# A change to a kernel

A Trainium2 kernel in raw Bass. Each change is traced through the code before it is run; then its result is given, and at the end why.

## The inputs

From the reference program:

~~~python
kernel_name = 'mk_flamingo_gated_d1_seqx_r4_98ec34'
~~~

The reference program's inputs, by name, type and shape:

~~~text
x: float32 [4, 512, 512]
ctx_512: float32 [4, 512, 128]
g_xattn: float32 [1]
g_ffn: float32 [1]
L0_xattn_Wq: float32 [128, 128]
L0_xattn_Wk: float32 [128, 128]
L0_xattn_gamma_raw: float32 []
L0_ffn_router_w: float32 [512, 8]
L0_ffn_gate_up_w: float32 [8, 512, 512]
L0_ffn_down_w: float32 [8, 256, 512]
L0_ffn_shared_gate_w: float32 [512, 256]
L0_ffn_shared_up_w: float32 [512, 256]
L0_ffn_shared_down_w: float32 [256, 512]
~~~

## The kernel

This version passes the check below. Parts that the changes do not touch are left out, as marked.

~~~python
from contextlib import ExitStack
import concourse.bass as bass
from concourse import mybir
F32 = mybir.dt.float32
F16 = mybir.dt.float16
BF16 = mybir.dt.bfloat16
I32 = mybir.dt.int32
U32 = mybir.dt.uint32
U8 = mybir.dt.uint8
I8 = mybir.dt.int8
ALU = mybir.AluOpType
ACT = mybir.ActivationFunctionType
AX_X = mybir.AxisListType.X
P = 128
EPS = 1e-5
TOP_K_RATIO = 0.3
HEADS = 4
BIG = 1e30
COUNTS = 5
Z_START = 0.52
def flamingo_gated_block(nc, x, ctx_in, g_xattn, g_ffn, wq, wk, gamma_raw, router_w, gate_up_w, down_w,
                         sh_gate_w, sh_up_w, sh_down_w, out):
    B, N, D = x.shape
    C = ctx_in.shape[2]
    E, _, F2 = gate_up_w.shape
    I = F2 // 2
    T = B * N
    RT = N // P
    GRP = P // RT
    DC = D // P
    IC = I // P
    CAP = T // P
    COLS = E * CAP
    MT = 2 * T // P + E - 1
    ROW = D + E
    SCALE = 1.0 / (float(C // HEADS) ** 0.5 * HEADS)
    KTH = max(1, int(N * TOP_K_RATIO))
    WIN = 8
    AIM = KTH - WIN / 2 - 0.5
    SHARE = (2, 1, 1, 1)
    DENS = N * 0.348
    SAMPLE = N // 2
    OWN = 2
    STRIDES = (1.1, 0.7, 0.6, 0.3)
    XG = 4
    assert C == P and N == D == 512 and COLS == P and F2 == 512 and RT == 4 and B == 4
    EARLY = -(-(2 * 2 * N - E * (P - 1)) // P)
    PLAN = ((0, EARLY), (EARLY, MT))
    assert EARLY == 9 and MT == 39
    PARTS = ((0, 0, 2), (0, 2, 4), (1, 0, 4), (2, 0, 4), (3, 0, 4))
    def part_of(b, i):
        return [n for n, (bb, lo, hi) in enumerate(PARTS) if b == bb and lo <= i < hi][0]
    JOBS = ([("S", n) for n in range(2 * RT)] + [("M", t) for t in range(4)]
            + [("S", n) for n in range(2 * RT, 3 * RT)] + [("M", t) for t in range(4, 7)]
            + [("S", n) for n in range(3 * RT, 4 * RT)] + [("M", t) for t in range(7, MT)])
    NJ = len(JOBS)
    def is_m(j):
        return JOBS[j][0] == "M"
    def m_count(j):
        return sum(1 for kind, _ in JOBS[:j] if kind == "M")
    def x_slot(j):
        kind, n = JOBS[j]
        return n % RT if kind == "S" else 2 + n % 2
    def job_of(kind, n):
        return JOBS.index((kind, n))
    def s_count_like(j):
        return sum(1 for k in range(j) if JOBS[k][0] == "S" and k % 2 == j % 2)
    def shared_before(j):
        last = [n for kind, n in JOBS[:j] if kind == "S"]
        return last[-1] if last and j - job_of("S", last[-1]) <= RT else None
# ... lines 71 to 73 left out
    x2_rows = nc.dram_tensor("x2_rows", (T + P, ROW), F32).ap()
    with ExitStack() as stack:
        def sb(name, shape, dt=F32):
            return stack.enter_context(nc.sbuf_tensor(name, shape, dt))
        def sem(name):
            return stack.enter_context(nc.semaphore(name))
        w_gu = sb("w_gu", [P, E * DC * F2])
        w_dn = sb("w_dn", [P, E * IC * D])
# ... lines 82 to 84 left out
        sim = sb("sim", [P, B, RT, N])
        tmp = sb("tmp", [P, RT, N])
        ge_words = sb("ge_words", [P, N])
        junk = sb("junk", [P, RT - min(SHARE), N], I8)
        xs = sb("xs", [P, 2, RT, D])
        x2 = sb("x2", [P, RT, D])
        xT = sb("xT", [P, RT, DC, P])
        xg = sb("xg", [P, XG, ROW])
        y_sb = sb("y_sb", [P, 2, D])
        silu = sb("silu", [P, I])
        h = sb("h", [P, I])
        hT = sb("hT", [P, 2, IC, P])
# ... lines 97 to 141 left out
        msumx = sb("msumx", [P, COLS], BF16)
        tab_f = sb("tab_f", [P, P])
        unused = sb("unused", [P, MT - EARLY])
        col_v = sb("col_v", [P, 4])
        el_b = sb("el_b", [P, 1], BF16)
        place = sb("place", [P, MT - EARLY])
        part_i = sb("part_i", [P, 3], I32)
        cols = sb("cols", [P, 8])
        part, r_of, e_of, thr_col, spare = cols[:, 0:1], cols[:, 1:2], cols[:, 2:3], cols[:, 3:5], cols[:, 5:6]
        idx = sb("idx", [P, MT], I32)
        etab = sb("etab", [1, MT], I32)
        oh_e = sb("oh_e", [P, MT, E], BF16)
        p_t = sb("p_t", [P, XG])
        p_junk = sb("p_junk", [P, XG, E])
        ident = sb("ident", [P, P])
        upper = sb("upper", [P, P], BF16)
        ones = sb("ones", [P, P], BF16)
        iota = sb("iota", [P, P])
        iota8 = iota[:, 0:E]
        iota_h = sb("iota_h", [P, P], F16)
        f_b = [stack.enter_context(nc.psum_tensor(f"front{n}", [P, 512], F32)) for n in range(2)]
        x_b = stack.enter_context(nc.psum_tensor("turned_x", [P, 512], F32))
        h_b = stack.enter_context(nc.psum_tensor("turned_h", [P, 512], F32))
        y_b = [stack.enter_context(nc.psum_tensor(f"down{n}", [P, 512], F32)) for n in range(2)]
        g_b = [stack.enter_context(nc.psum_tensor(f"gate_up{n}", [P, 512], F32)) for n in range(2)]
# ... lines 167 to 174 left out
        in_slot = tmp[:, 2, :].bitcast(F16).rearrange("p (n r) -> p n r", r=P)
        in_col = tmp[:, 3, :].bitcast(F16).rearrange("p (n c) -> p n c", c=COLS)
        zeros = xg[:, 0, :]
        ge = ge_words[:, :].bitcast(U8).rearrange("p (i n) -> p i n", i=RT)
        def sim_bank(n):
            if n < 2 * RT:
                return (f_b[0], f_b[1], y_b[0], y_b[1], g_b[0], g_b[1], f_b[0], f_b[1])[n]
            if n < 3 * RT:
                return (y_b[0], y_b[1], g_b[0], g_b[1])[n % RT]
            return x_b
        def rank_bank(b):
            return (x_b if b == 0 else f_b[0])[:, 0:RT * E]
# ... lines 187 to 192 left out
        exw_in = sem("exw_in")
# ... lines 194 to 229 left out
        at_ps = sem("at_ps")
# ... lines 231 to 238 left out
        x2t_ps = sem("x2t_ps")
# ... lines 240 to 257 left out
        place_ready = sem("place_ready")
        table_ps = sem("table_ps")
        table_used = sem("table_used")
        idx_ps = sem("idx_ps")
        plan_ready = sem("plan_ready")
        gu_ps = sem("gu_ps")
        silu_ready = sem("silu_ready")
        h_ready = sem("h_ready")
        ht_ps = sem("ht_ps")
        ht_done = sem("ht_done")
        y_ps = sem("y_ps")
        y_done = sem("y_done")
# ... lines 270 to 274 left out
        rows_out = [sem(f"rows_out_{b}") for b in range(B)]
        payload_out = [sem(f"payload_out_{b}") for b in range(B)]
        base_out = [sem(f"base_out_{b}") for b in range(B)]
# ... lines 278 to 286 left out
            def load_ctx(b):
                sp.dma_start(ctx_sb[:, b], ctx_v[b]).then_inc(ctx_loaded[b], 16)
# ... lines 289 to 374 left out
        def _(pool):
            steps = [0]
            G = nc.gpsimd
            def link(ins):
                steps[0] += 1
                ins.then_inc(pool_step, 1)
                pool.wait_ge(pool_step, steps[0])
# ... lines 382 to 397 left out
            def root_of_rows(b):
                pool.wait_ge(ln_in, b + 1)
                G.tensor_tensor(lnout[:, b % 2], lnin[:, b % 2], half[:, 1], ALU.pow).then_inc(ln_out, 1)
# ... lines 401 to 407 left out
            def shared(j):
                n = JOBS[j][1]
                pool.wait_ge(y_done, j + 1)
                pool.wait_ge(base_out[n // RT], 16)
                G.dma_start(out_v[n // RT][:, n % RT], y_sb[:, j % 2], accum_op=ALU.add).then_inc(shared_out[j % 2], 16)
            def gather(t):
                if t == 0:
                    pool.wait_ge(plan_ready, 1)
                    for b in range(2):
                        pool.wait_ge(rows_out[b], 16)
                        pool.wait_ge(payload_out[b], 16)
                    pool.wait_ge(dummy_out, 32)
                if t == EARLY:
                    pool.wait_ge(plan_ready, 2)
                    for b in range(2, B):
                        pool.wait_ge(rows_out[b], 16)
                        pool.wait_ge(payload_out[b], 16)
                if t >= XG:
                    pool.wait_ge(xt_ps, t - XG + 1)
                    pool.wait_ge(p_ready, t - XG + 1)
                G.indirect_dma_start(out=xg[:, t % XG, :], out_offset=None,
                                     in_=x2_rows[0:2 * N, :] if t < EARLY else x2_rows[:, :],
                                     in_offset=bass.IndirectOffsetOnAxis(ap=idx[:, t:t + 1], axis=0)
                                     ).then_inc(gathered[t % XG], 16)
            def scatter(t):
                j = job_of("M", t)
                pool.wait_ge(y_done, j + 1)
                if t == 0:
                    for m in range(2):
                        pool.wait_ge(shared_out[m], 16 * RT)
                else:
                    pool.wait_ge(scattered, 16 * t)
                if t == EARLY:
                    for m in range(2):
                        pool.wait_ge(shared_out[m], 16 * 2 * RT)
                G.indirect_dma_start(out=out[0:2 * N, :] if t < EARLY else out[:, :],
                                     out_offset=bass.IndirectOffsetOnAxis(ap=idx[:, t:t + 1], axis=0),
                                     in_=y_sb[:, j % 2, :], in_offset=None, compute_op=ALU.add
                                     ).then_inc(scattered, 16)
            root_of_rows(0)
# ... lines 448 to 490 left out
            shared(20)
            shared(21)
            shared(22)
            for t in range(7, MT - 6):
                if t + XG < MT:
                    gather(t + XG)
                scatter(t)
            gather(37)
            gather(38)
            scatter(33)
            scatter(34)
            scatter(35)
            scatter(36)
            scatter(37)
            scatter(38)
        @block.scalar
        def _(act):
            A = nc.scalar
            values, logits = [0], [0]
            def turned_ctx(b):
                act.wait_ge(ctxT_ps, b + 1)
                A.copy(ctxT[b], x_b[:, :]).then_inc(ctxT_ready, 1)
            def turned_q(b):
                act.wait_ge(qT_ps, b + 1)
                A.copy(qT[b], h_b[:, :]).then_inc(qT_ready, 1)
            def sim_of(b, i):
                n = RT * b + i
# ... lines 518 to 578 left out
            def silu_of(j):
                act.wait_ge(gu_ps, j + 1)
                if j:
                    act.wait_ge(h_ready, j)
                if is_m(j):
                    t = JOBS[j][1]
                    act.wait_ge(p_ready, t + 1)
                    A.activation(silu[:, :], g_b[j % 2][:, 0:I], ACT.Silu,
                                 scale=p_t[:, t % XG:t % XG + 1]).then_inc(silu_ready, 1)
                else:
                    A.activation(silu[:, :], g_b[j % 2][:, 0:I], ACT.Silu).then_inc(silu_ready, 1)
            def turned_h(j):
                act.wait_ge(ht_ps, m_count(j) + 1)
                if j >= 2:
                    act.wait_ge(y_ps, j - 1)
                A.copy(hT[:, j % 2], h_b[:, 0:I].rearrange("p (c t) -> p c t", c=IC)).then_inc(ht_done, 1)
            def turned_rows(t):
                j = job_of("M", t)
                act.wait_ge(xt_ps, t + 1)
                act.wait_ge(gu_ps, slot_uses_before(j))
                before = shared_before(j)
                if before is not None:
                    act.wait_ge(logitT_ps, before // RT + 1)
                A.copy(xT[:, x_slot(j)], x_b[:, :].rearrange("p (c t) -> p c t", c=DC)).then_inc(xt_done, 1)
            def y_of(j):
                act.wait_ge(y_ps, j + 1)
                if j >= 2:
                    if is_m(j - 2):
                        act.wait_ge(scattered, 16 * m_count(j - 1))
                    else:
                        act.wait_ge(shared_out[j % 2], 16 * s_count_like(j))
                A.activation(y_sb[:, j % 2], y_b[j % 2][:, :], ACT.Copy, scale=gates[:, 1:2]).then_inc(y_done, 1)
            act.dma_start(wqk[:, 0], wq).then_inc(wqk_in, 16)
            act.dma_start(wqk[:, 1], wk).then_inc(wqk_in, 16)
            act.wait_ge(scal_in, 48)
            A.activation(scal_t[0:1, 3:4], scal[0:1, 0:1], ACT.Silu)
            A.activation(scal_t[0:1, 0:2], scal[0:1, 0:2], ACT.Tanh)
            A.activation(scal_t[0:1, 2:3], scal[0:1, 2:3], ACT.Tanh, scale=0.5).then_inc(scal_ready, 1)
            act.wait_ge(gates_bc, 1)
            A.copy(gates[:, 0:3], g_b[1][:, 0:3]).then_inc(gates_ready, 1)
            turned_ctx(0)
            turned_q(0)
# ... lines 621 to 766 left out
            y_of(18)
            silu_of(20)
            turned_rows(7)
            turned_rows(8)
            silu_of(21)
            y_of(19)
            silu_of(22)
            silu_of(23)
            silu_of(24)
            turned_rows(9)
            y_of(20)
            y_of(21)
            turned_rows(10)
            turned_h(23)
            y_of(22)
            turned_h(24)
            silu_of(25)
            silu_of(26)
            y_of(23)
            turned_h(25)
            y_of(24)
            turned_rows(11)
            turned_h(26)
            y_of(25)
            for j in range(27, NJ - 6):
                silu_of(j)
                if j + 1 < NJ:
                    turned_rows(JOBS[j + 1][1])
                y_of(j - 1)
                turned_h(j)
            silu_of(49)
            turned_rows(34)
            y_of(48)
            turned_h(49)
            silu_of(50)
            turned_rows(35)
            y_of(49)
            turned_h(50)
            silu_of(51)
            turned_rows(36)
            y_of(50)
            turned_h(51)
            silu_of(52)
            turned_rows(37)
            y_of(51)
            turned_h(52)
            silu_of(53)
            y_of(52)
            turned_h(53)
            turned_rows(38)
            y_of(53)
            silu_of(54)
            turned_h(54)
            y_of(54)
        @block.tensor
        def _(pe):
            TE = nc.tensor
# ... lines 824 to 891 left out
            def table(b):
                pe.wait_ge(slot_oh, b + 1)
                for n in range(2 * RT):
                    mm = TE.matmul(f_b[0][:, 0:P], in_col[:, n], in_slot[:, n], start=(n == 0), stop=(n == 2 * RT - 1))
                mm.then_inc(table_ps, 1)
            def count_pairs(g):
                pe.wait_ge(msum_ready, g + 1)
                TE.matmul(f_b[1][:, 0:1], msumx[:, :], ones[:, 0:1], start=True, stop=True).then_inc(n_ps, 1)
            def order_columns(g):
                pe.wait_ge(elig_ready, g + 1)
                TE.matmul(f_b[1][:, 0:1], upper[:, :], el_b[:, :], start=True, stop=True).then_inc(pos_ps, 1)
            def name_rows(g):
                lo, hi = PLAN[g]
                pe.wait_ge(place_ready, g + 1)
                pe.wait_ge(table_used, 2 * g + 2)
                TE.matmul(f_b[1][:, 0:hi - lo], tab_f[:, :], place[:, 0:hi - lo], start=True, stop=True)
                TE.matmul(f_b[1][:, 64:64 + hi - lo], e_of.to_broadcast([P, P]), place[:, 0:hi - lo], start=True,
                          stop=True).then_inc(idx_ps, 1)
            experts = {}
            def load_expert(t):
                if t == 0:
                    pe.wait_ge(plan_ready, 1)
                if t == EARLY:
                    pe.wait_ge(plan_ready, 2)
                experts[t] = pe.value_load(etab[0:1, t:t + 1], min_val=0, max_val=E - 1)
            def turn_rows(t):
                load_expert(t)
                pe.wait_ge(gathered[t % XG], 16 * (t // XG + 1))
                if t:
                    pe.wait_ge(xt_done, t)
                for c in range(DC):
                    mm = TE.transpose(x_b[:, c * P:(c + 1) * P], xg[:, t % XG, c * P:(c + 1) * P], ident[:, :])
                mm.then_inc(xt_ps, 1)
            def up(j):
                kind, n = JOBS[j]
                if j >= 2:
                    pe.wait_ge(h_ready, j - 1)
                if kind == "S":
                    pe.wait_ge(x2t_done, n + 1)
                    if n == 0:
                        pe.wait_ge(shw_in, 48)
                else:
                    pe.wait_ge(xt_done, n + 1)
                    if n == 0:
                        pe.wait_ge(exw_in, 2 * 16 * E)
                if kind == "S":
                    for f in range(F2 // P):
                        for c in range(DC):
                            mm = TE.matmul(g_b[j % 2][:, f * P:(f + 1) * P], w_shgu[:, c, f * P:(f + 1) * P],
                                           xT[:, x_slot(j), c], start=(c == 0), stop=(c == DC - 1))
                else:
                    for c in range(DC):
                        mm = TE.matmul(g_b[j % 2][:, :], xT[:, x_slot(j), c],
                                       w_gu[:, bass.ds(experts[n] * (DC * F2) + c * F2, F2)], start=(c == 0),
                                       stop=(c == DC - 1))
                mm.then_inc(gu_ps, 1)
            def turn_h(j):
                pe.wait_ge(h_ready, j + 1)
                if m_count(j):
                    pe.wait_ge(ht_done, m_count(j))
                for c in range(IC):
                    mm = TE.transpose(h_b[:, c * P:(c + 1) * P], h[:, c * P:(c + 1) * P], ident[:, :])
                mm.then_inc(ht_ps, 1)
            def down(j):
                kind, n = JOBS[j]
                if kind == "S":
                    pe.wait_ge(h_ready, j + 1)
                else:
                    pe.wait_ge(ht_done, m_count(j) + 1)
                if j >= 2:
                    pe.wait_ge(y_done, j - 1)
                for c in range(IC):
                    if kind == "S":
                        w = w_shdn[:, c, :]
                    else:
                        w = w_dn[:, bass.ds(experts[n] * (IC * D) + c * D, D)]
                    mm = TE.matmul(y_b[j % 2][:, :], hT[:, j % 2, c], w, start=(c == 0), stop=(c == IC - 1))
                mm.then_inc(y_ps, 1)
            warm(0, 7)
            turn_ctx(0)
# ... lines 972 to 1163 left out
            order_columns(1)
            pe.wait_ge(rank_used, 4)
            table(3)
            turn_rows(7)
            name_rows(1)
            down(19)
            turn_rows(8)
            down(20)
            up(23)
            up(24)
            turn_rows(9)
            down(21)
            up(25)
            turn_h(23)
            turn_rows(10)
            down(22)
            up(26)
            turn_h(24)
            down(23)
            turn_h(25)
            down(24)
            turn_rows(11)
            turn_h(26)
            down(25)
            for j in range(27, NJ - 6):
                up(j)
                if j + 1 < NJ:
                    turn_rows(JOBS[j + 1][1])
                down(j - 1)
                turn_h(j)
            up(49)
            turn_rows(34)
            down(48)
            turn_h(49)
            up(50)
            turn_rows(35)
            down(49)
            turn_h(50)
            up(51)
            turn_rows(36)
            down(50)
            turn_h(51)
            up(52)
            turn_rows(37)
            down(51)
            turn_h(52)
            up(53)
            down(52)
            turn_h(53)
            turn_rows(38)
            down(53)
            up(54)
            turn_h(54)
            down(54)
        @block.vector
        def _(dve):
            steps = [0]
            tables = [0]
            V = nc.vector
            def link(ins):
                steps[0] += 1
                ins.then_inc(vector_step, 1)
                dve.wait_ge(vector_step, steps[0])
            def columns():
# ... lines 1228 to 1230 left out
                link(V.tensor_copy(r_of, part_i[:, 2:3]))
                V.tensor_copy(e_of, part_i[:, 1:2])
                V.tensor_scalar(thr_col[:, 0:1], r_of, float(P), float(P), ALU.mult, ALU.add)
                V.tensor_scalar(thr_col[:, 1:2], r_of, float(P), 1.0, ALU.mult, ALU.add)
                V.tensor_scalar(spare, part, float(T + 1), None, ALU.add)
            def row_stats(b):
                dve.wait_ge(x_in[b], 16)
                for i in range(RT):
                    ins = V.bn_stats(statx[:, i], xs[:, b % 2, i])
                link(ins)
                row_spread(b)
            def row_spread(b):
                for i in range(RT):
                    ins = V.bn_aggr(mvx[:, b % 2, i], statx[:, i])
                link(ins)
                V.tensor_scalar(lnin[:, b % 2], mvx[:, b % 2, :, 1], EPS, None, ALU.add).then_inc(ln_in, 1)
            def row_affine(b):
                dve.wait_ge(ln_out, b + 1)
# ... lines 1249 to 1445 left out
            def add_table(b):
                dve.wait_ge(table_ps, b + 1)
                ps = f_b[0][:, 0:P]
                if b == 0:
                    V.tensor_copy(tab_f[:, :], ps).then_inc(table_used, 1)
                else:
                    dve.wait_ge(table_used, b)
                    if b >= 2:
                        dve.wait_ge(idx_ps, 1)
                    V.tensor_tensor(tab_f[:, :], tab_f[:, :], ps, ALU.add).then_inc(table_used, 1)
            def sum_pairs(g):
                q = (2 * g + 1) % 2
                dve.wait_ge(mask_ready, 2 * g + 2)
                V.tensor_copy(msumx[:, :].rearrange("p (e r) -> p e r", e=E),
                              mpre[:, q, RT].unsqueeze(2).to_broadcast([P, E, CAP])).then_inc(msum_ready, 1)
            def choose_columns(g):
                dve.wait_ge(n_ps, g + 1)
                if g == 0:
                    link(V.tensor_scalar(col_v[:, 0:1], f_b[1][:, 0:1], thr_col[:, 0:1], None, ALU.is_ge))
                else:
                    link(V.scalar_tensor_tensor(col_v[:, 0:1], f_b[1][:, 0:1], thr_col[:, 1:2], col_v[:, 2:3],
                                                ALU.is_ge, ALU.mult))
                V.tensor_copy(el_b[:, :], col_v[:, 0:1]).then_inc(elig_ready, 1)
            def place_columns(g):
                lo, hi = PLAN[g]
                dve.wait_ge(pos_ps, g + 1)
                if g:
                    dve.wait_ge(idx_ps, g)
                link(V.tensor_copy(col_v[:, 1:2], f_b[1][:, 0:1]))
                V.tensor_scalar(place[:, 0:hi - lo], iota[:, 0:hi - lo], col_v[:, 1:2], col_v[:, 0:1],
                                ALU.is_equal, ALU.mult).then_inc(place_ready, 1)
                if g == 0:
                    link(V.scalar_tensor_tensor(col_v[:, 3:4], col_v[:, 1:2], float(hi - lo), col_v[:, 0:1],
                                                ALU.is_lt, ALU.mult))
                    link(V.tensor_scalar(col_v[:, 2:3], col_v[:, 3:4], -1.0, 1.0, ALU.mult, ALU.add))
            def read_plan(g):
                lo, hi = PLAN[g]
                dve.wait_ge(idx_ps, g + 1)
                link(V.tensor_scalar(unused[:, 0:hi - lo], f_b[1][:, 0:hi - lo], 0.0, spare, ALU.is_equal, ALU.mult))
                V.scalar_tensor_tensor(idx[:, lo:hi], f_b[1][:, 0:hi - lo], 1.0, unused[:, 0:hi - lo], ALU.subtract, ALU.add)
                V.tensor_copy(etab[:, lo:hi], f_b[1][0:1, 64:64 + hi - lo])
                V.tensor_tensor(oh_e[:, lo:hi], f_b[1][:, 64:64 + hi - lo].unsqueeze(2).to_broadcast([P, hi - lo, E]),
                                iota8.unsqueeze(1).to_broadcast([P, hi - lo, E]), ALU.is_equal).then_inc(plan_ready, 1)
                dve.wait_ge(plan_ready, g + 1)
            def weight_of(t):
                r = t % XG
                dve.wait_ge(gathered[r], 16 * (t // XG + 1))
                if t >= XG:
                    dve.wait_ge(h_ready, job_of("M", t - XG) + 1)
                V.scalar_tensor_tensor(p_junk[:, r], xg[:, r, D:ROW], 1.0, oh_e[:, t],
                                       ALU.mult, ALU.mult, accum_out=p_t[:, r:r + 1]).then_inc(p_ready, 1)
            def gate(j):
                dve.wait_ge(silu_ready, j + 1)
                if is_m(j):
                    t = JOBS[j][1]
                    dve.wait_ge(p_ready, t + 1)
                    if t:
                        dve.wait_ge(ht_ps, t)
                    V.scalar_tensor_tensor(h[:, :], g_b[j % 2][:, I:F2], p_t[:, t % XG:t % XG + 1], silu[:, :],
                                           ALU.mult, ALU.mult).then_inc(h_ready, 1)
                else:
                    if j >= 2:
                        dve.wait_ge(y_ps, j - 1)
                    V.tensor_tensor(hT[:, j % 2].rearrange("p c t -> p (c t)"), g_b[j % 2][:, I:F2], silu[:, :],
                                    ALU.mult).then_inc(h_ready, 1)
# ... lines 1511 to 1683 left out
            gate(20)
            choose_columns(1)
            place_columns(1)
            add_table(3)
            read_plan(1)
            gate(21)
            gate(22)
            gate(23)
            weight_of(9)
            weight_of(10)
            gate(24)
            for j in range(25, NJ - 6):
                gate(j)
                t = JOBS[j][1]
                if t + 2 < MT:
                    weight_of(t + 2)
            gate(49)
            weight_of(35)
            weight_of(36)
            gate(50)
            weight_of(37)
            weight_of(38)
            gate(51)
            gate(52)
            gate(53)
            gate(54)
_INS = ["x", "ctx_512", "g_xattn", "g_ffn", "L0_xattn_Wq", "L0_xattn_Wk", "L0_xattn_gamma_raw", "L0_ffn_router_w",
        "L0_ffn_gate_up_w", "L0_ffn_down_w", "L0_ffn_shared_gate_w", "L0_ffn_shared_up_w", "L0_ffn_shared_down_w"]
def kernel(**inputs):
    import numpy as _np
    import concourse.bacc as _bacc
    from concourse import mybir as _mybir
    from concourse.bass_utils import run_bass_kernel_spmd as _run
    nc = _bacc.Bacc("TRN2", target_bir_lowering=False, num_devices=1)
    arrays, args = {}, []
    for name in _INS:
        a = _np.ascontiguousarray(inputs[name])
        if a.size == 1:
            a = a.reshape(1, 1)
        arrays[f"in_{name}_dram"] = a
        args.append(nc.dram_tensor(f"in_{name}_dram", a.shape, _mybir.dt.from_np(a.dtype), kind="ExternalInput").ap())
    b, n, d = inputs["x"].shape
    out = nc.dram_tensor("out_dram", (b * n + 128, d), _mybir.dt.from_np(_np.dtype("float32")), kind="ExternalOutput").ap()
    flamingo_gated_block(nc, *args, out)
    r = _run(nc, [arrays], core_ids=[0])
    return r.results[0]["out_dram"][:b * n].reshape(b, n, d)
~~~

## The check

Each version is built for the chip and then run in the instruction-level simulator with its race detector on. The run must end, and the outputs must be finite and agree with the reference within bounds. A version can fail by a data race, a semaphore race, a deadlock, NaN or inf, wrong values, a read of memory that it has not written, or a refusal by the build. The simulator fills memory that was never written with NaN and refuses most reads of bytes that still belong to an earlier tile.

## Change 1, to the kernel above

~~~diff
--- before.py
+++ after.py
@@ -31,7 +31,9 @@
     IC = I // P
     CAP = T // P
     COLS = E * CAP
-    MT = 2 * T // P + E - 1
+    UNIT = P // 4
+    MIX = 9
+    MT = 34
     ROW = D + E
     SCALE = 1.0 / (float(C // HEADS) ** 0.5 * HEADS)
     KTH = max(1, int(N * TOP_K_RATIO))
@@ -45,8 +47,14 @@
     XG = 4
     assert C == P and N == D == 512 and COLS == P and F2 == 512 and RT == 4 and B == 4
     EARLY = -(-(2 * 2 * N - E * (P - 1)) // P)
-    PLAN = ((0, EARLY), (EARLY, MT))
-    assert EARLY == 9 and MT == 39
+    FULL = -(-(2 * T - E * (P - 1)) // P)
+    PLAN = ((0, EARLY), (EARLY, FULL))
+    UNITS = 4 * MIX
+    assert EARLY == 9 and FULL == 25 and MT == FULL + MIX
+    assert (2 * T - E) // UNIT + E - 4 * FULL <= UNITS
+    MIXED = (10, 13, 16, 19, 22, 25, 28, 31, 33)
+    def column_of(t):
+        return FULL + MIXED.index(t) if t in MIXED else t - sum(1 for m in MIXED if m < t)
     PARTS = ((0, 0, 2), (0, 2, 4), (1, 0, 4), (2, 0, 4), (3, 0, 4))
     def part_of(b, i):
         return [n for n, (bb, lo, hi) in enumerate(PARTS) if b == bb and lo <= i < hi][0]
@@ -54,6 +62,8 @@
             + [("S", n) for n in range(2 * RT, 3 * RT)] + [("M", t) for t in range(4, 7)]
             + [("S", n) for n in range(3 * RT, 4 * RT)] + [("M", t) for t in range(7, MT)])
     NJ = len(JOBS)
+    def mixed_at(j):
+        return MIXED.index(JOBS[j][1]) if JOBS[j][0] == "M" and JOBS[j][1] in MIXED else None
     def is_m(j):
         return JOBS[j][0] == "M"
     def m_count(j):
@@ -142,14 +152,15 @@
         msumx = sb("msumx", [P, COLS], BF16)
         tab_f = sb("tab_f", [P, P])
         unused = sb("unused", [P, MT - EARLY])
-        col_v = sb("col_v", [P, 4])
+        col_v = sb("col_v", [P, 9])
         el_b = sb("el_b", [P, 1], BF16)
-        place = sb("place", [P, MT - EARLY])
+        place = sb("place", [P, FULL - EARLY])
         part_i = sb("part_i", [P, 3], I32)
-        cols = sb("cols", [P, 8])
-        part, r_of, e_of, thr_col, spare = cols[:, 0:1], cols[:, 1:2], cols[:, 2:3], cols[:, 3:5], cols[:, 5:6]
+        cols = sb("cols", [P, 10])
+        part, r_of, e_of, thr_col, spare = cols[:, 0:1], cols[:, 1:2], cols[:, 2:3], cols[:, 3:4], cols[:, 4:5]
+        dump, thr_u = cols[:, 5:6], cols[:, 6:10]
         idx = sb("idx", [P, MT], I32)
-        etab = sb("etab", [1, MT], I32)
+        etab = sb("etab", [1, FULL], I32)
         oh_e = sb("oh_e", [P, MT, E], BF16)
         p_t = sb("p_t", [P, XG])
         p_junk = sb("p_junk", [P, XG, E])
@@ -175,6 +186,19 @@
         in_slot = tmp[:, 2, :].bitcast(F16).rearrange("p (n r) -> p n r", r=P)
         in_col = tmp[:, 3, :].bitcast(F16).rearrange("p (n c) -> p n c", c=COLS)
         zeros = xg[:, 0, :]
+        tmp_flat = tmp[:, :, :].rearrange("p i n -> p (i n)")
+        place_q = tmp[:, 1, 0:4 * UNITS].rearrange("p (q u) -> p q u", q=4)
+        place_u = tmp[:, 1, 4 * UNITS:5 * UNITS]
+        after_u = tmp[:, 1, 5 * UNITS:6 * UNITS]
+        own4 = tmp[:, 1, 6 * UNITS:6 * UNITS + 4]
+        first4 = tmp[:, 1, 6 * UNITS + 4:6 * UNITS + 8]
+        row_f = tmp[:, 3, 0:MIX]
+        twin = tmp[:, 3, 16:16 + MIX]
+        idx_s = tmp[:, 3, 32:32 + MIX].bitcast(I32)
+        etab_u = tmp[0:1, 3, 64:64 + UNITS].bitcast(I32)
+        unit_gu = sim[:, :, :, :].rearrange("p b i n -> p b (i n)")
+        unit_dn = xs[:, :, :, :].rearrange("p q (a c) d -> p (q a) (c d)", c=2)
+        fold_m = x2[:, :, :].rearrange("p i d -> p (i d)")
         ge = ge_words[:, :].bitcast(U8).rearrange("p (i n) -> p i n", i=RT)
         def sim_bank(n):
             if n < 2 * RT:
@@ -260,6 +284,15 @@
         table_used = sem("table_used")
         idx_ps = sem("idx_ps")
         plan_ready = sem("plan_ready")
+        share_ready = sem("share_ready")
+        unit_ps = sem("unit_ps")
+        twin_ps = sem("twin_ps")
+        twins_done = sem("twins_done")
+        scatter_ready = sem("scatter_ready")
+        gu_staged = sem("gu_staged")
+        dn_staged = sem("dn_staged")
+        fold_ps = sem("fold_ps")
+        folded = sem("folded")
         gu_ps = sem("gu_ps")
         silu_ready = sem("silu_ready")
         h_ready = sem("h_ready")
@@ -427,11 +460,16 @@
                     pool.wait_ge(p_ready, t - XG + 1)
                 G.indirect_dma_start(out=xg[:, t % XG, :], out_offset=None,
                                      in_=x2_rows[0:2 * N, :] if t < EARLY else x2_rows[:, :],
-                                     in_offset=bass.IndirectOffsetOnAxis(ap=idx[:, t:t + 1], axis=0)
+                                     in_offset=bass.IndirectOffsetOnAxis(ap=idx[:, column_of(t):column_of(t) + 1], axis=0)
                                      ).then_inc(gathered[t % XG], 16)
             def scatter(t):
                 j = job_of("M", t)
                 pool.wait_ge(y_done, j + 1)
+                m = mixed_at(j)
+                rows = idx[:, column_of(t):column_of(t) + 1] if m is None else idx_s[:, m:m + 1]
+                if m is not None:
+                    pool.wait_ge(folded, m + 1)
+                    pool.wait_ge(scatter_ready, 1)
                 if t == 0:
                     for m in range(2):
                         pool.wait_ge(shared_out[m], 16 * RT)
@@ -441,7 +479,7 @@
                     for m in range(2):
                         pool.wait_ge(shared_out[m], 16 * 2 * RT)
                 G.indirect_dma_start(out=out[0:2 * N, :] if t < EARLY else out[:, :],
-                                     out_offset=bass.IndirectOffsetOnAxis(ap=idx[:, t:t + 1], axis=0),
+                                     out_offset=bass.IndirectOffsetOnAxis(ap=rows, axis=0),
                                      in_=y_sb[:, j % 2, :], in_offset=None, compute_op=ALU.add
                                      ).then_inc(scattered, 16)
             root_of_rows(0)
@@ -491,18 +529,10 @@
             shared(20)
             shared(21)
             shared(22)
-            for t in range(7, MT - 6):
+            for t in range(7, MT):
                 if t + XG < MT:
                     gather(t + XG)
                 scatter(t)
-            gather(37)
-            gather(38)
-            scatter(33)
-            scatter(34)
-            scatter(35)
-            scatter(36)
-            scatter(37)
-            scatter(38)
         @block.scalar
         def _(act):
             A = nc.scalar
@@ -608,6 +638,19 @@
                     else:
                         act.wait_ge(shared_out[j % 2], 16 * s_count_like(j))
                 A.activation(y_sb[:, j % 2], y_b[j % 2][:, :], ACT.Copy, scale=gates[:, 1:2]).then_inc(y_done, 1)
+            def stage_down(m, g):
+                if m == 0 and g == 0:
+                    act.wait_ge(plan_ready, 2)
+                    act.wait_ge(exw_in, 2 * 16 * E)
+                    act.wait_ge(base_out[2], 16)
+                    act.wait_ge(base_out[3], 16)
+                if m and g == 0:
+                    act.wait_ge(y_ps, job_of("M", MIXED[m - 1]) + 1)
+                e = act.value_load(etab_u[0:1, 4 * m + g:4 * m + g + 1], min_val=0, max_val=E - 1)
+                A.copy(unit_dn[:, g], w_dn[:, bass.ds(e * (IC * D), IC * D)]).then_inc(dn_staged, 1)
+            def folded_y(j):
+                act.wait_ge(fold_ps, mixed_at(j) + 1)
+                A.copy(y_sb[:, j % 2], f_b[0][:, :]).then_inc(folded, 1)
             act.dma_start(wqk[:, 0], wq).then_inc(wqk_in, 16)
             act.dma_start(wqk[:, 1], wk).then_inc(wqk_in, 16)
             act.wait_ge(scal_in, 48)
@@ -767,57 +810,42 @@
             y_of(18)
             silu_of(20)
             turned_rows(7)
-            turned_rows(8)
             silu_of(21)
             y_of(19)
             silu_of(22)
+            turned_rows(8)
+            y_of(20)
             silu_of(23)
+            turned_h(23)
             silu_of(24)
+            y_of(21)
             turned_rows(9)
-            y_of(20)
-            y_of(21)
-            turned_rows(10)
-            turned_h(23)
+            stage_down(0, 0)
             y_of(22)
             turned_h(24)
+            stage_down(0, 1)
             silu_of(25)
-            silu_of(26)
+            turned_rows(10)
             y_of(23)
+            y_of(24)
             turned_h(25)
-            y_of(24)
-            turned_rows(11)
-            turned_h(26)
-            y_of(25)
-            for j in range(27, NJ - 6):
+            stage_down(0, 2)
+            stage_down(0, 3)
+            for j in range(26, NJ):
                 silu_of(j)
                 if j + 1 < NJ:
                     turned_rows(JOBS[j + 1][1])
+                if mixed_at(j - 2) is not None:
+                    folded_y(j - 2)
                 y_of(j - 1)
                 turned_h(j)
-            silu_of(49)
-            turned_rows(34)
-            y_of(48)
-            turned_h(49)
-            silu_of(50)
-            turned_rows(35)
-            y_of(49)
-            turned_h(50)
-            silu_of(51)
-            turned_rows(36)
-            y_of(50)
-            turned_h(51)
-            silu_of(52)
-            turned_rows(37)
-            y_of(51)
-            turned_h(52)
-            silu_of(53)
-            y_of(52)
-            turned_h(53)
-            turned_rows(38)
-            y_of(53)
-            silu_of(54)
-            turned_h(54)
-            y_of(54)
+                for k in (1, 2):
+                    m = mixed_at(j - k)
+                    if m is not None and m + 1 < MIX:
+                        for g in (2 * k - 2, 2 * k - 1):
+                            stage_down(m + 1, g)
+            y_of(NJ - 1)
+            folded_y(NJ - 1)
         @block.tensor
         def _(pe):
             TE = nc.tensor
@@ -900,22 +928,54 @@
             def order_columns(g):
                 pe.wait_ge(elig_ready, g + 1)
                 TE.matmul(f_b[1][:, 0:1], upper[:, :], el_b[:, :], start=True, stop=True).then_inc(pos_ps, 1)
+            def order_units():
+                pe.wait_ge(share_ready, 1)
+                TE.matmul(f_b[1][:, 1:2], upper[:, :], el_b[:, :], start=True, stop=True).then_inc(unit_ps, 1)
             def name_rows(g):
                 lo, hi = PLAN[g]
                 pe.wait_ge(place_ready, g + 1)
                 pe.wait_ge(table_used, 2 * g + 2)
                 TE.matmul(f_b[1][:, 0:hi - lo], tab_f[:, :], place[:, 0:hi - lo], start=True, stop=True)
-                TE.matmul(f_b[1][:, 64:64 + hi - lo], e_of.to_broadcast([P, P]), place[:, 0:hi - lo], start=True,
-                          stop=True).then_inc(idx_ps, 1)
+                mm = TE.matmul(f_b[1][:, 64:64 + hi - lo], e_of.to_broadcast([P, P]), place[:, 0:hi - lo], start=True,
+                               stop=True)
+                if g == 1:
+                    by_group = place_q.rearrange("p q (s g) -> p q g s", g=4)
+                    all_group = place_u.rearrange("p (s g) -> p g s", g=4)
+                    for r in range(4):
+                        at = slice(r * UNIT, (r + 1) * UNIT)
+                        for q in range(4):
+                            TE.matmul(f_b[1][at, hi - lo:MT - lo], tab_f[:, q * UNIT:(q + 1) * UNIT], by_group[:, q, r],
+                                      start=(q == 0), stop=(q == 3))
+                        TE.matmul(f_b[1][at, 64 + hi - lo:64 + MT - lo], e_of.to_broadcast([P, UNIT]), all_group[:, r],
+                                  start=True, stop=True)
+                    mm = TE.matmul(f_b[1][0:1, 128:128 + UNITS], e_of, place_u, start=True, stop=True)
+                mm.then_inc(idx_ps, 1)
+            def twin_rows(k):
+                pe.wait_ge(plan_ready, 2)
+                if k == 2:
+                    pe.wait_ge(twins_done, 1)
+                for m in range(4 * k, min(4 * k + 4, MIX)):
+                    mm = TE.matmul(f_b[k % 2][:, (m % 4) * P:(m % 4 + 1) * P], row_f[:, m:m + 1].to_broadcast([P, P]),
+                                   ident[:, :], start=True, stop=True)
+                mm.then_inc(twin_ps, 1)
+            def fold(j):
+                m = mixed_at(j)
+                pe.wait_ge(y_done, j + 1)
+                pe.wait_ge(twins_done, 3)
+                if m:
+                    pe.wait_ge(folded, m)
+                TE.matmul(f_b[0][:, :], fold_m[:, m * P:(m + 1) * P], y_sb[:, j % 2], start=True,
+                          stop=True).then_inc(fold_ps, 1)
             experts = {}
             def load_expert(t):
                 if t == 0:
                     pe.wait_ge(plan_ready, 1)
                 if t == EARLY:
                     pe.wait_ge(plan_ready, 2)
-                experts[t] = pe.value_load(etab[0:1, t:t + 1], min_val=0, max_val=E - 1)
+                experts[t] = pe.value_load(etab[0:1, column_of(t):column_of(t) + 1], min_val=0, max_val=E - 1)
             def turn_rows(t):
-                load_expert(t)
+                if t not in MIXED:
+                    load_expert(t)
                 pe.wait_ge(gathered[t % XG], 16 * (t // XG + 1))
                 if t:
                     pe.wait_ge(xt_done, t)
@@ -939,6 +999,13 @@
                         for c in range(DC):
                             mm = TE.matmul(g_b[j % 2][:, f * P:(f + 1) * P], w_shgu[:, c, f * P:(f + 1) * P],
                                            xT[:, x_slot(j), c], start=(c == 0), stop=(c == DC - 1))
+                elif mixed_at(j) is not None:
+                    pe.wait_ge(gu_staged, 4 * mixed_at(j) + 4)
+                    for c in range(DC):
+                        for r in range(4):
+                            at = slice(r * UNIT, (r + 1) * UNIT)
+                            mm = TE.matmul(g_b[j % 2][at, :], xT[:, x_slot(j), c, at], unit_gu[:, r, c * F2:(c + 1) * F2],
+                                           start=(c == 0), stop=(c == DC - 1))
                 else:
                     for c in range(DC):
                         mm = TE.matmul(g_b[j % 2][:, :], xT[:, x_slot(j), c],
@@ -960,6 +1027,15 @@
                     pe.wait_ge(ht_done, m_count(j) + 1)
                 if j >= 2:
                     pe.wait_ge(y_done, j - 1)
+                if mixed_at(j) is not None:
+                    pe.wait_ge(dn_staged, 4 * mixed_at(j) + 4)
+                    for c in range(IC):
+                        for r in range(4):
+                            at = slice(r * UNIT, (r + 1) * UNIT)
+                            mm = TE.matmul(y_b[j % 2][at, :], hT[:, j % 2, c, at], unit_dn[:, r, c * D:(c + 1) * D],
+                                           start=(c == 0), stop=(c == IC - 1))
+                    mm.then_inc(y_ps, 1)
+                    return
                 for c in range(IC):
                     if kind == "S":
                         w = w_shdn[:, c, :]
@@ -1165,56 +1241,36 @@
             pe.wait_ge(rank_used, 4)
             table(3)
             turn_rows(7)
+            order_units()
             name_rows(1)
             down(19)
             turn_rows(8)
             down(20)
             up(23)
+            twin_rows(0)
             up(24)
+            turn_h(23)
+            down(21)
             turn_rows(9)
-            down(21)
+            twin_rows(1)
+            down(22)
+            turn_h(24)
             up(25)
-            turn_h(23)
             turn_rows(10)
-            down(22)
-            up(26)
-            turn_h(24)
             down(23)
+            twin_rows(2)
+            down(24)
             turn_h(25)
-            down(24)
-            turn_rows(11)
-            turn_h(26)
-            down(25)
-            for j in range(27, NJ - 6):
+            for j in range(26, NJ):
                 up(j)
+                if mixed_at(j - 2) is not None:
+                    fold(j - 2)
                 if j + 1 < NJ:
                     turn_rows(JOBS[j + 1][1])
                 down(j - 1)
                 turn_h(j)
-            up(49)
-            turn_rows(34)
-            down(48)
-            turn_h(49)
-            up(50)
-            turn_rows(35)
-            down(49)
-            turn_h(50)
-            up(51)
-            turn_rows(36)
-            down(50)
-            turn_h(51)
-            up(52)
-            turn_rows(37)
-            down(51)
-            turn_h(52)
-            up(53)
-            down(52)
-            turn_h(53)
-            turn_rows(38)
-            down(53)
-            up(54)
-            turn_h(54)
-            down(54)
+            down(NJ - 1)
+            fold(NJ - 1)
         @block.vector
         def _(dve):
             steps = [0]
@@ -1231,8 +1287,10 @@
                 link(V.tensor_copy(r_of, part_i[:, 2:3]))
                 V.tensor_copy(e_of, part_i[:, 1:2])
                 V.tensor_scalar(thr_col[:, 0:1], r_of, float(P), float(P), ALU.mult, ALU.add)
-                V.tensor_scalar(thr_col[:, 1:2], r_of, float(P), 1.0, ALU.mult, ALU.add)
                 V.tensor_scalar(spare, part, float(T + 1), None, ALU.add)
+                V.tensor_scalar(dump, part, float(T), None, ALU.add)
+                for q in range(4):
+                    V.tensor_scalar(thr_u[:, q:q + 1], r_of, float(P), float(q * UNIT + 1), ALU.mult, ALU.add)
             def row_stats(b):
                 dve.wait_ge(x_in[b], 16)
                 for i in range(RT):
@@ -1461,10 +1519,11 @@
             def choose_columns(g):
                 dve.wait_ge(n_ps, g + 1)
                 if g == 0:
-                    link(V.tensor_scalar(col_v[:, 0:1], f_b[1][:, 0:1], thr_col[:, 0:1], None, ALU.is_ge))
+                    link(V.tensor_scalar(col_v[:, 0:1], f_b[1][:, 0:1], thr_col, None, ALU.is_ge))
                 else:
-                    link(V.scalar_tensor_tensor(col_v[:, 0:1], f_b[1][:, 0:1], thr_col[:, 1:2], col_v[:, 2:3],
-                                                ALU.is_ge, ALU.mult))
+                    link(V.tensor_copy(col_v[:, 4:5], f_b[1][:, 0:1]))
+                    V.tensor_scalar(own4, thr_u, col_v[:, 4:5], col_v[:, 2:3], ALU.is_le, ALU.mult)
+                    link(V.scalar_tensor_tensor(col_v[:, 0:1], col_v[:, 4:5], thr_col, col_v[:, 2:3], ALU.is_ge, ALU.mult))
                 V.tensor_copy(el_b[:, :], col_v[:, 0:1]).then_inc(elig_ready, 1)
             def place_columns(g):
                 lo, hi = PLAN[g]
@@ -1472,27 +1531,74 @@
                 if g:
                     dve.wait_ge(idx_ps, g)
                 link(V.tensor_copy(col_v[:, 1:2], f_b[1][:, 0:1]))
-                V.tensor_scalar(place[:, 0:hi - lo], iota[:, 0:hi - lo], col_v[:, 1:2], col_v[:, 0:1],
-                                ALU.is_equal, ALU.mult).then_inc(place_ready, 1)
+                ins = V.tensor_scalar(place[:, 0:hi - lo], iota[:, 0:hi - lo], col_v[:, 1:2], col_v[:, 0:1],
+                                      ALU.is_equal, ALU.mult)
                 if g == 0:
-                    link(V.scalar_tensor_tensor(col_v[:, 3:4], col_v[:, 1:2], float(hi - lo), col_v[:, 0:1],
-                                                ALU.is_lt, ALU.mult))
+                    ins.then_inc(place_ready, 1)
+                link(V.scalar_tensor_tensor(col_v[:, 3:4], col_v[:, 1:2], float(hi - lo), col_v[:, 0:1],
+                                            ALU.is_lt, ALU.mult))
+                if g == 0:
                     link(V.tensor_scalar(col_v[:, 2:3], col_v[:, 3:4], -1.0, 1.0, ALU.mult, ALU.add))
+                else:
+                    link(V.tensor_scalar(col_v[:, 5:6], col_v[:, 3:4], -1.0, 1.0, ALU.mult, ALU.add))
+                    link(V.tensor_scalar(own4, own4, col_v[:, 5:6], None, ALU.mult))
+                    link(V.tensor_reduce(col_v[:, 6:7], own4, AX_X, ALU.add))
+                    V.tensor_copy(el_b[:, :], col_v[:, 6:7]).then_inc(share_ready, 1)
+            def place_units():
+                dve.wait_ge(unit_ps, 1)
+                link(V.tensor_copy(col_v[:, 7:8], f_b[1][:, 1:2]))
+                V.tensor_scalar(first4, iota[:, 0:4], col_v[:, 7:8], None, ALU.add)
+                V.tensor_scalar(after_u, iota[:, 0:UNITS], col_v[:, 7:8], None, ALU.is_ge)
+                link(V.tensor_tensor(col_v[:, 8:9], col_v[:, 7:8], col_v[:, 6:7], ALU.add))
+                for q in range(4):
+                    V.tensor_scalar(place_q[:, q], iota[:, 0:UNITS], first4[:, q:q + 1], own4[:, q:q + 1],
+                                    ALU.is_equal, ALU.mult)
+                V.scalar_tensor_tensor(place_u, iota[:, 0:UNITS], col_v[:, 8:9], after_u, ALU.is_lt,
+                                       ALU.mult).then_inc(place_ready, 1)
             def read_plan(g):
                 lo, hi = PLAN[g]
+                to = hi if g == 0 else MT
                 dve.wait_ge(idx_ps, g + 1)
-                link(V.tensor_scalar(unused[:, 0:hi - lo], f_b[1][:, 0:hi - lo], 0.0, spare, ALU.is_equal, ALU.mult))
-                V.scalar_tensor_tensor(idx[:, lo:hi], f_b[1][:, 0:hi - lo], 1.0, unused[:, 0:hi - lo], ALU.subtract, ALU.add)
+                link(V.tensor_scalar(unused[:, 0:to - lo], f_b[1][:, 0:to - lo], 0.0, spare, ALU.is_equal, ALU.mult))
+                V.scalar_tensor_tensor(idx[:, lo:to], f_b[1][:, 0:to - lo], 1.0, unused[:, 0:to - lo], ALU.subtract, ALU.add)
                 V.tensor_copy(etab[:, lo:hi], f_b[1][0:1, 64:64 + hi - lo])
-                V.tensor_tensor(oh_e[:, lo:hi], f_b[1][:, 64:64 + hi - lo].unsqueeze(2).to_broadcast([P, hi - lo, E]),
-                                iota8.unsqueeze(1).to_broadcast([P, hi - lo, E]), ALU.is_equal).then_inc(plan_ready, 1)
+                if g == 1:
+                    V.scalar_tensor_tensor(row_f, f_b[1][:, hi - lo:to - lo], 1.0, unused[:, hi - lo:to - lo],
+                                           ALU.subtract, ALU.add)
+                    V.tensor_copy(etab_u, f_b[1][0:1, 128:128 + UNITS])
+                V.tensor_tensor(oh_e[:, lo:to], f_b[1][:, 64:64 + to - lo].unsqueeze(2).to_broadcast([P, to - lo, E]),
+                                iota8.unsqueeze(1).to_broadcast([P, to - lo, E]), ALU.is_equal).then_inc(plan_ready, 1)
                 dve.wait_ge(plan_ready, g + 1)
+            def find_twins(k):
+                dve.wait_ge(twin_ps, k + 1)
+                if k == 0:
+                    dve.wait_ge(rows_out[B - 1], 16)
+                    dve.wait_ge(x2t_ps, RT * B)
+                for m in range(4 * k, min(4 * k + 4, MIX)):
+                    others = f_b[k % 2][:, (m % 4) * P:(m % 4 + 1) * P]
+                    V.tensor_scalar(fold_m[:, m * P:(m + 1) * P], others, row_f[:, m:m + 1], None, ALU.is_equal)
+                    ins = V.scalar_tensor_tensor(tmp_flat[:, m * P:(m + 1) * P], others, row_f[:, m:m + 1], upper[:, :],
+                                                 ALU.is_equal, ALU.mult, accum_out=twin[:, m:m + 1])
+                ins.then_inc(twins_done, 1)
+            def scatter_rows():
+                dve.wait_ge(twins_done, 3)
+                link(V.tensor_scalar(unused[:, 0:MIX], row_f, dump, None, ALU.subtract))
+                link(V.tensor_tensor(unused[:, 0:MIX], unused[:, 0:MIX], twin[:, :], ALU.mult))
+                V.tensor_tensor(idx_s, row_f, unused[:, 0:MIX], ALU.subtract).then_inc(scatter_ready, 1)
+            def stage_up(m, g):
+                if m == 0 and g == 0:
+                    dve.wait_ge(exw_in, 2 * 16 * E)
+                    dve.wait_ge(at_ps, RT * B)
+                if m and g == 0:
+                    dve.wait_ge(gu_ps, job_of("M", MIXED[m - 1]) + 1)
+                e = dve.value_load(etab_u[0:1, 4 * m + g:4 * m + g + 1], min_val=0, max_val=E - 1)
+                V.tensor_copy(unit_gu[:, g], w_gu[:, bass.ds(e * (DC * F2), DC * F2)]).then_inc(gu_staged, 1)
             def weight_of(t):
                 r = t % XG
                 dve.wait_ge(gathered[r], 16 * (t // XG + 1))
                 if t >= XG:
                     dve.wait_ge(h_ready, job_of("M", t - XG) + 1)
-                V.scalar_tensor_tensor(p_junk[:, r], xg[:, r, D:ROW], 1.0, oh_e[:, t],
+                V.scalar_tensor_tensor(p_junk[:, r], xg[:, r, D:ROW], 1.0, oh_e[:, column_of(t)],
                                        ALU.mult, ALU.mult, accum_out=p_t[:, r:r + 1]).then_inc(p_ready, 1)
             def gate(j):
                 dve.wait_ge(silu_ready, j + 1)
@@ -1684,29 +1790,35 @@
             gate(20)
             choose_columns(1)
             place_columns(1)
+            gate(21)
             add_table(3)
+            place_units()
+            gate(22)
             read_plan(1)
-            gate(21)
-            gate(22)
+            stage_up(0, 0)
             gate(23)
             weight_of(9)
+            stage_up(0, 1)
+            find_twins(0)
+            gate(24)
+            stage_up(0, 2)
             weight_of(10)
-            gate(24)
-            for j in range(25, NJ - 6):
+            find_twins(1)
+            stage_up(0, 3)
+            gate(25)
+            find_twins(2)
+            weight_of(11)
+            scatter_rows()
+            for j in range(26, NJ):
                 gate(j)
                 t = JOBS[j][1]
                 if t + 2 < MT:
                     weight_of(t + 2)
-            gate(49)
-            weight_of(35)
-            weight_of(36)
-            gate(50)
-            weight_of(37)
-            weight_of(38)
-            gate(51)
-            gate(52)
-            gate(53)
-            gate(54)
+                for k in (0, 1):
+                    m = mixed_at(j - k)
+                    if m is not None and m + 1 < MIX:
+                        for g in (2 * k, 2 * k + 1):
+                            stage_up(m + 1, g)
 _INS = ["x", "ctx_512", "g_xattn", "g_ffn", "L0_xattn_Wq", "L0_xattn_Wk", "L0_xattn_gamma_raw", "L0_ffn_router_w",
         "L0_ffn_gate_up_w", "L0_ffn_down_w", "L0_ffn_shared_gate_w", "L0_ffn_shared_up_w", "L0_ffn_shared_down_w"]
 def kernel(**inputs):
~~~

### Trace

1. The diff in order.
- Constants: MT 39→34, FULL=25, MIX=9, UNIT=32, UNITS=36, `MIXED`, `column_of`, `mixed_at`.
- SBUF: `col_v` gets 9 columns, `cols` 10, `place` 16, `etab` 25. Views are laid over `tmp`, `sim`, `xs` and `x2`.
- Nine new semaphores, among them `share_ready`, `unit_ps`, `twin_ps`, `folded`.
- Pool: `gather` and `scatter` index through `column_of` or `idx_s`; one loop runs to MT.
- Scalar: `stage_down`, `folded_y`, a reordered tail.
- Tensor: `order_units`, a larger `name_rows(1)`, `twin_rows`, `fold`, 32-row matmuls in `up` and `down`, a reordered tail.
- Vector: new thresholds, a changed `choose_columns`, `place_columns` and `read_plan`, new `place_units`, `find_twins`, `scatter_rows`, `stage_up`, a reordered tail.

2. Constants. COLS=128 and CAP=16 give E=8. FULL = ceil((4096−1016)/128) = ceil(24.06) = 25. The unit bound is 4088//32+8−100 = 127+8−100 = 35 ≤ 36. `column_of(9)`=9, `column_of(11)`=10, `column_of(32)`=24, `column_of(10)`=25, `column_of(33)`=33. All 34 columns are covered once.

3. Job numbers, needed for every wait. S0–7 are j=0–7, M0–3 are 8–11, S8–11 are 12–15, M4–6 are 16–18, S12–15 are 19–22, and M7 is 23. So NJ=50, mixed t=10 is j=26 and t=33 is j=49. The explicit calls for 20–25 and the loops from 26 agree with this.

4. Views. `unit_gu` is [P,4,2048], and DC*F2=2048. `unit_dn` is [P,4,1024], and IC*D=1024. `fold_m` needs 9*128=1152 of 2048 columns. `tmp[:, 1]` holds 6*36+8=224 of 512 words.
Does `tmp_flat`, written to column 1151, destroy live data? It reaches `tmp[:, 1]` and `tmp[:, 2, 0:128]`. The TensorE readers there are `name_rows(1)` and `table(3)`. `find_twins` follows `read_plan(1)`, which waits `idx_ps` 2, behind both on the TensorE queue. That closes it for these two. Row 3, with `row_f`, `idx_s` and `etab_u`, is not touched. The earlier users of `tmp[:, 1]` are left out.

5. PSUM in `name_rows(1)`. Per r, four matmuls go to `f_b[1][at, 16:25]`, with start only at q=0. The following start=True on columns 80:89 of the same quadrant clears bits after that sum is finished, and the Trainium skill's PSUM page says that clearing touches bits and leaves data alone. No two accumulations are open at once in a quadrant. Output partitions start at 0, 32, 64, 96, which the TensorE page allows as column tiles. The values stand.

6. `el_b` reuse. `place_columns(1)` rewrites it after `pos_ps` 2, so `order_columns(1)` has finished reading, and `order_units` waits `share_ready`. The counts 0 to 4 are exact in BF16.

7. `place_ready`. Now `place_columns` increments only under `if g == 0:`, and `place_units` ends in `.then_inc(place_ready, 1)`. `name_rows(1)` does `pe.wait_ge(place_ready, g + 1)`, value 2, so it needs `place_units`. It also does `pe.wait_ge(table_used, 2 * g + 2)`, value 4, so it needs `add_table(3)`.

8. The VectorE order at this point is `gate(20)`, `choose_columns(1)`, `place_columns(1)`, `gate(21)`, `add_table(3)`, `place_units()`, `gate(22)`, `read_plan(1)`. Before the change, `gate(21)` stood behind `add_table(3)` and `read_plan(1)`. Does the moved gate wait for something behind the plan on TensorE?
Job 21 is S14, so the else branch runs: `dve.wait_ge(y_ps, j - 1)`, which is `y_ps` ≥ 20. It protects `hT[:, 1]`, last read by `down(19)`.

9. Where the twentieth `y_ps` comes from. Each `down` ends in one `mm.then_inc(y_ps, 1)`, and `y_of(j)` waits `y_ps` j+1, which fixes one increment per job in job order. `down(0)` to `down(18)` give 19. The twentieth is `down(19)`.
TensorE's order is `order_columns(1)`, the `rank_used` wait, `table(3)`, `turn_rows(7)`, `order_units()`, `name_rows(1)`, `down(19)`. So `down(19)` sits behind `name_rows(1)`.

10. Simulated to the stop.
- VectorE: `gate(20)` needs `y_ps` 19, which `down(18)` gives. `choose_columns(1)` raises `elig_ready` to 2. `order_columns(1)` raises `pos_ps` to 2. `place_columns(1)` raises `share_ready` to 1 and leaves `place_ready` at 1.
- TensorE: `table(3)` raises `table_ps` to 4 if its left-out producers arrive, `turn_rows(7)` goes if its gather has landed, and `order_units()` raises `unit_ps` to 1. `name_rows(1)` then waits for `place_ready` 2 with the value at 1, and `table_used` is at 3.
- VectorE: `gate(21)` first waits `silu_ready` 22. ScalarE supplies this: `turned_rows(7)` needs `xt_ps` 8, and `silu_of(21)` needs `h_ready` 21 from `gate(20)`. It then waits `y_ps` 20 with the value at 19.
VectorE holds `add_table(3)` and `place_units()` behind `gate(21)`. TensorE holds `down(19)` behind `name_rows(1)`. Each waits on the other.

11. Can anything break the circle? The waits are in the engines' instruction streams, so later instructions of the same stream do not pass them. TensorE's reorder window, by the skill's TensorE page, moves only weight loads, and matmuls keep program order. `place_ready` has no other producer in the changed text, and `y_ps` cannot be raised by left-out lines without spoiling `y_of`. Under the old order `add_table(3)` came before `gate(21)`, and `place_ready` 2 came from `place_columns(1)`, so the plan never needed `down(19)`. If something in the left-out part stalls earlier, the run still stops.

12. Remaining places, briefly. `gate(22)` stands ahead of `read_plan(1)` and waits `y_ps` 21 from `down(20)`. That adds a dependence on pool order that is left out, but it is met only later. `fold` reads `y_sb` after `y_done`, and `folded_y` rewrites it after `fold_ps`. `scatter` waits `folded` m+1. `twin_rows(2)` waits `twins_done` 1 before it reuses `f_b[0]`. `stage_up` and `stage_down` wait for the last mixed `up` or `down` before they overwrite. No earlier fault shows.

13. Weighing. The circle between `gate(21)` (`y_ps` 20) and `name_rows(1)` (`place_ready` 2, `table_used` 4) does not depend on timing, and it comes before any use of the mixed tiles. The forecast is a hang: the run should stop with VectorE and TensorE waiting on each other.

Verdict before the run: it deadlocks (chance of passing: 3 in 100).

### Result

The version deadlocked.

~~~text
DeadlockException: Deadlock detected!
simulate(): machine quiescent with 6 timeline(s) still parked — deadlock:
  Core 0: DVE waits for PE, PE waits for DVE.
  The program has branches, so an instruction said to be still to come may never run.
  Core 0: DVE is stuck at I-6400 (TensorTensor, kernel.py:1615): y_ps (Sem196) is 19 and must be >= 20. PE I-3384 (Matmult, kernel.py:1044) would add 1, but comes 26 instructions after I-3357, where PE is stuck; 30 more instructions would add to it.
  Core 0: PE is stuck at I-3357 (EventSemaphore, just before kernel.py:938): place_ready (Sem177) is 1 and must be >= 2. DVE I-6416 (TensorScalarPtr, kernel.py:1556) would add 1, but comes 11 instructions after I-6400, where DVE is stuck.
  Core 0: SP is stuck at I-136 (EventSemaphore): shared_out_even (Sem219) is 96 and must be >= 128. PL I-314 (DMACopy, kernel.py:445) would add 16, but comes 14 instructions after I-293, where PL is stuck; 1 more instruction would add to it.
  Core 0: ACT is stuck at I-1123 (EventSemaphore, just before kernel.py:640): y_ps (Sem196) is 19 and must be >= 20. PE I-3384 (Matmult, kernel.py:1044) would add 1, but comes 26 instructions after I-3357, where PE is stuck; 30 more instructions would add to it.
  Core 0: PL is stuck at I-293 (EventSemaphore, just after kernel.py:481): plan_ready (Sem181) is 1 and must be >= 2. DVE I-6427 (TensorTensor, kernel.py:1569) would add 1, but comes 19 instructions after I-6400, where DVE is stuck.
~~~

## Trying a fix

Steps 8 to 10 found it: the message has DVE in `gate(21)` with `y_ps` 19 of 20 and PE in `name_rows(1)` with `place_ready` 1 of 2. The moved gates must follow `read_plan(1)`; `gate(22)` rests on `down(20)` and likely Pool order.

~~~diff
--- before.py
+++ after.py
@@ -1791,9 +1791,9 @@
             choose_columns(1)
             place_columns(1)
-            gate(21)
             add_table(3)
             place_units()
+            read_plan(1)
+            gate(21)
             gate(22)
-            read_plan(1)
             stage_up(0, 0)
             gate(23)
~~~

`place_units()` needs only `unit_ps` from `order_units()`, ahead of `name_rows(1)`, so `place_ready` 2 and `table_used` 4 arrive without `down(19)`. The plan then frees Pool, and `down(19)` and `down(20)` feed the two gates. No counts or sizes change. The mixed tiles now run for the first time: the views over `sim`, `xs`, `x2` and `tmp` have earlier users in left-out lines, so a hidden race remains the main risk. Chance of passing: 77 in 100.

The patched version passed the check.

The run confirms that the circle is gone and that the mixed tiles pass the check; the patched version was not run on a chip. It cures the fault but gives up running `gate(21)` and `gate(22)` ahead of the plan. "The moved gates must follow `read_plan(1)`" is too strong: by the printed waits `gate(21)` need only follow `place_units()` (not run). Placing `gate(22)` there rests on a guess at Pool's left-out order, untested alone.

## Why change 1 failed

The rule comes from the code, and the message confirms it: two in-order streams deadlock when each holds the other's missing increment behind its own wait. Before the change the calls that feed `name_rows(1)` all stood ahead of `gate(21)`, so the plan could finish before that gate waited for `down(19)`. Moving `add_table(3)` alone would not restore this, since `place_units()` would still follow `gate(21)` (not run).

A chip would likely hang as well: the Trainium skill's page on debugging hangs lists unsatisfiable semaphore waits as a cause. Not run there.

The trace in hindsight. The forecast of a deadlock was right. Steps 7 to 10 decided it and hold, above all step 9, which places the twentieth `y_ps` behind `name_rows(1)`. Step 10 rested on left-out producers of `table_ps` and on a landed gather; the message settles these, since TensorE did reach the `place_ready` wait. Its `table_used` of 3 is not printed in the message. Step 12 left open the Pool order behind `gate(22)`. The stop comes earlier, and the patched version puts `read_plan(1)` ahead of that gate, so neither run settles that doubt.

To carry over. When a change moves one engine's call ahead of others, or moves a semaphore's increment to a later call, list what that call waits for and check that no producer it needs, directly or through a further engine, is queued behind a wait fed by the calls now postponed.
